# A change to a kernel

A Trainium2 kernel in raw Bass. Each change is traced through the code before it is run; then its result is given, and at the end why.

## The kernel

This version passes the check below. Parts that the changes do not touch are left out, as marked.

~~~python
from contextlib import ExitStack, contextmanager
import concourse.bass as bass
from concourse import mybir
F32 = mybir.dt.float32
R32 = mybir.dt.float32r
I32 = mybir.dt.int32
ALU = mybir.AluOpType
ACT = mybir.ActivationFunctionType
AX = mybir.AxisListType
P = 128
D = 256
H = D // P
N = 3125
TP = 125
NT = N // TP
GT = 5
NG = NT // GT
# ... lines 18 to 21 left out
RW = 100
RR = NCH // RW
# ... lines 24 to 46 left out
    def link(self, engine, instruction):
        self(instruction)
        engine.wait_ge(self.sem, self.value)
# ... lines 50 to 67 left out
NE = 8
# ... lines 69 to 80 left out
UG = RR
UB = 2
# ... lines 83 to 93 left out
F_RET = F_MOE + NUN * MT
F_FFN1 = F_RET + NG * 2 * 4
Y_MOE = NT
Y_EXP = Y_MOE + NT
Q_MOE = NG
Q_ROWS = Q_MOE
# ... lines 100 to 117 stand in the diff
Y_AGG = Y_RET + NT
G_RING = 6
# ... lines 120 to 122 left out
def build(nc, ctx, a, out):
# ... lines 124 to 246 left out
    g_base, g_slot, g_node, g_first, g_end = [sb(k, [RW, 1], F32, s1) for k in ("g_base", "g_slot", "g_node", "g_first", "g_end")]
# ... lines 248 to 355 left out
    lg = sb("lg", [TP, NT, NE], F32, s6)
# ... lines 357 to 414 left out
    fraw = sb("fraw", [P, 3 * H, D], F32, s9)
    be5 += [sb("be51", [BR, 2, D], R32, s9), sb("be52", [BR, 1, D], R32, s9)]
    fw = [[sb(f"fw0{k}", [P, 3 * H, D], R32, s9) for k in range(2)], []]
# ... lines 418 to 422 left out
    fw[1].append(sb("fw11", [P, 3 * H, D], R32, s9))
# ... lines 424 to 434 left out
    d_banks = [pa[:, 0], pa[:, 1], pa[:, 2]]
# ... lines 436 to 446 stand in the diff
        if m == first_of(m):
# ... lines 448 to 450 left out
        F_B[m], F = F, F + 2
        Y_ADDS.append(Y_ADDS[-1] + SUB[UNIT_LIST[m][2]][1])
    R_A, R_B = {}, {}
    F = F_RET
    for m in range(2 * NG):
        if m == 0:
            R_A[m], F = F, F + 2
        if m + 1 < 2 * NG:
# ... lines 459 to 467 stand in the diff
        return range(SUB[m % 2][1] - 1)
# ... lines 469 to 484 stand in the diff
    def chunk_used(k):
        n, c = divmod(k, UG)
# ... lines 487 to 498 stand in the diff
    ret_banks = [pg[:, 0], pt[:, 0]]
# ... lines 500 to 503 left out
    def tile_bank(m, i):
        return tile_ring[(y_unit(m) - y_unit(first_of(m)) + i) % len(tile_ring)]
    def up_bank(m, F):
        return up_ring[(F - F_A[first_of(m)]) % len(up_ring)]
# ... lines 508 to 557 left out
    def hi_lo_products(ps, lhs, rhs, first=True, last=True):
# ... lines 559 to 610 left out
    def _(sp):
# ... lines 612 to 616 left out
        part = E - full * row
# ... lines 618 to 621 left out
        def edge_rows(to, flat, first, n, at=0, size=row, k=1):
# ... lines 623 to 645 left out
        edge_rows(attrs, flat_attr, full, 1, 0, part, k=2)
# ... lines 647 to 694 left out
        for k, (l, g) in enumerate(slots):
# ... lines 696 to 701 left out
            for i in range(MSG_SLOT[g]):
                if i == 2 and g == NG - 1 and l + 1 < NL:
                    sp.wait_ge(s["up_ps"], F_LAYER * (l + 1))
                    up_load(l + 1)
                    sp.wait_ge(s["act_used"], F_LAYER * (l + 1) + 4)
# ... lines 707 to 793 left out
                sp.dma_start(to, of).then_inc(s[f"t1_st{t % GT}"], 16)
        p9(gwf[:, :, :], a["L1_ffn_Wr"].rearrange("(h p) e -> p h e", p=P))
        p9(lgb[:, :], a["L1_ffn_br"].rearrange("(o e) -> o e", o=1).to_broadcast([TP, NE]))
        def expert_loads(w):
            if w:
                sp.wait_ge(s["f_split"], w)
# ... lines 800 to 807 stand in the diff
        sp.wait_ge(s["dve7"], 3)
# ... lines 809 to 820 stand in the diff
    def _(pool):
        me = Tally(s["pool_w"])
# ... lines 823 to 831 left out
        me(nc.gpsimd.affine_select(out=ident[:, :], in_=ident[:, :], compare_op=ALU.not_equal, fill=1.0,
                                   base=0, pattern=[[-1, P]], channel_multiplier=1))
        bl = blocks[:, :].rearrange("p (b e) -> p b e", e=32)
        me(nc.gpsimd.affine_select(out=bl, in_=bl, compare_op=ALU.is_ge, fill=0.0,
                                   base=0, pattern=[[-32, 4], [0, 32]], channel_multiplier=1))
        me.join(pool)
        me(nc.gpsimd.affine_select(out=bl, in_=bl, compare_op=ALU.is_ge, fill=0.0,
                                   base=31, pattern=[[32, 4], [0, 32]], channel_multiplier=-1))
# ... lines 840 to 878 left out
        for part in range(2):
# ... lines 880 to 906 left out
        def ones_column(n):
            b = n % MSG_RING
            pool.wait_ge(s[f"msg_ld{b}"], past.get(f"msg_ld{b}", 0) + 16 * (n // MSG_RING + 1))
# ... lines 910 to 939 left out
        me(nc.gpsimd.affine_select(out=tri[:, :, :], in_=tri[:, :, :], compare_op=ALU.is_ge, fill=0.0,
                                   base=-1, pattern=[[1, NE], [-1, NE]], channel_multiplier=0))
        me(nc.gpsimd.affine_select(out=um[:, :], in_=um[:, :], compare_op=ALU.is_ge, fill=0.0,
                                   base=-1, pattern=[[1, TP]], channel_multiplier=-1))
# ... lines 944 to 998 left out
        def fetch_groups(groups):
            for k in range(groups.start * UG, groups.stop * UG):
                if k >= UB * UG:
                    pool.wait_ge(*chunk_used(k - UB * UG))
                n, c = divmod(k, UG)
                at = edge_group(n) * UG + c
                pool.indirect_dma_start(out=x_rows[:, n % UB, c, :].bitcast(F32), out_offset=None, in_=table1,
                                        in_offset=bass.IndirectOffsetOnAxis(ap=srcT[:, at:at + 1], axis=0)
                                        ).then_inc(s[f"rw{k % (UB * UG)}"], 16)
# ... lines 1008 to 1011 left out
        def row_root(h):
            t = TILES[h]
# ... lines 1014 to 1016 left out
        def head_roots(first, end):
            for n in range(first, end + 2):
                if n - 2 >= first:
                    row_root(n - 2)
                if n < end:
# ... lines 1022 to 1031 stand in the diff
        me.link(pool, nc.gpsimd.tensor_tensor(bo_raw[:, :], bo_raw[:, :], bo_up[:, 1:2].to_broadcast([BR, D]), ALU.mult))
        me.link(pool, nc.gpsimd.tensor_tensor(bo_hi[:, :].bitcast(F32), bo_hi[:, :].bitcast(F32), bo_up[:, 2:3].to_broadcast([BR, D]), ALU.mult))
        me.link(pool, nc.gpsimd.tensor_tensor(bo_raw[:, :], bo_raw[:, :], bo_hi[:, :].bitcast(F32), ALU.add))
        for i, b in enumerate(be5):
            n = min(2, GT - 2 * i)
            me(nc.gpsimd.tensor_tensor(b[:, :, :], bo_raw[:, :].unsqueeze(1).to_broadcast([BR, n, D]),
# ... lines 1038 to 1045 stand in the diff
        def transposes(t, j, src):
            pe.wait_ge(s["hn_ready"], t + 2)
# ... lines 1048 to 1062 left out
        pe.nop().then_inc(s["act_used"], 4)
# ... lines 1064 to 1111 left out
        def up(F, f, n, lhs, rhs, parts=H, bank=None, banks=2):
# ... lines 1113 to 1116 left out
            return last.then_inc(s["up_ps"], 1)
        def down(F, f, tiles, rhs, first, last, banks=unit_banks[0]):
            pe.wait_ge(s["f_lo"], F + 3)
# ... lines 1120 to 1123 left out
            mm.then_inc(s["act_used"], 1)
# ... lines 1125 to 1136 left out
        def turn_n(l, g, p):
            G = group(l, g)
            pe.wait_ge(s["n_ap"], G * GT + sum(PAIRS[p]))
# ... lines 1140 to 1145 left out
        def turn_h(l, g, p):
            G = group(l, g)
            pe.wait_ge(s["h_ap"], G * GT + sum(PAIRS[p]))
# ... lines 1149 to 1255 left out
        def mix_down(l, g, n):
# ... lines 1257 to 1260 left out
            pe.wait_ge(s["f_lo"], G * 2 * FT + n + 3)
# ... lines 1262 to 1273 left out
            mm.then_inc(s["act_used"], 1)
# ... lines 1275 to 1373 left out
        for _ in range(9):
            nc.tensor.matmul(pt[:, 0, 0:P], ones[:, :], ones[:, :], start=True, stop=True)
        for n in range(NCG):
            b = n % 2
            pe.wait_ge(s["msg_one"], n + 1)
            for q in range(PR):
                pe.wait_ge(s["wm_ready"], 2 * n + (1 if q < 2 else 2))
                pe.wait_ge(s["ax_ready"], n * PR + q + 1)
                if n:
                    pe.wait_ge(s["win_used"], (n - 1) * PR + q + 1)
# ... lines 1384 to 1394 left out
        with pe.If(rest_flag(pe) == 1):
            pe.wait_ge(s["win_used"], NPR)
# ... lines 1397 to 1457 left out
        def expert_up(u, f):
# ... lines 1459 to 1465 left out
            last.then_inc(s["up_ps"], 1)
        def expert_down(u, f):
# ... lines 1468 to 1476 left out
            mm.then_inc(s["act_used"], 1)
# ... lines 1478 to 1482 left out
        for _ in range(12):
# ... lines 1484 to 1532 left out
        def chunk_sums(q, to):
# ... lines 1534 to 1540 left out
            last.then_inc(s["win_ps" if c == UG - 1 else "ch_used"], 1)
        def window_blocks(chunks):
            for q in chunks:
                n = q // UG
                if q % UG == 0 and n >= 2:
                    pe.wait_ge(s["win_used"], groups_added(n - 1))
# ... lines 1547 to 1563 left out
        for _ in range(6):
# ... lines 1565 to 1592 left out
        pe.wait_ge(s["win_used"], groups_added(W_KV))
# ... lines 1594 to 1597 left out
        def ret_b_products(m):
            n = SUB[m % 2][1] * TS
            pe.wait_ge(s["f_lo"], R_A[m] + 4)
            for f in range(2):
                up(R_B[m] + f, f, n, lambda l, k: mw[l][:, k, f * P:(f + 1) * P], lambda r, k: act_[r][:, 2 * (m % 2) + k, 0:n])
        def ret_d(m):
            g, u = divmod(m, 2)
            first, n = SUB[u]
            pe.wait_ge(s["f_lo"], R_B[m] + 4)
            pe.wait_ge(s["y_used"], 3 + Y_RET + g * GT + first)
            for i in range(n):
# ... lines 1609 to 1613 left out
                else:
                    mm.then_inc(s["act_used"], 4)
# ... lines 1616 to 1640 left out
        def gate_product(i):
            g = TILES[i * GT] // GT
            pe.wait_ge(s["t_lo"], T_FFN1 + i * GT + GT + 2)
            pe.wait_ge(s["lgt_go"], past["lgt_go"] + 2 * i)
            for u, (first, n) in enumerate(SUB):
                for k in range(H):
                    last = hi_lo_products(pa[0:NE, u, 0:n * TS], lambda l: gw[l][:, k, :],
                                          lambda r: xT[r][:, g, k, first * TS:(first + n) * TS], k == 0, k == H - 1)
                last.then_inc(s["lgt_ps"], 1)
# ... lines 1650 to 1657 stand in the diff
                                        ).then_inc(s["lg_go"], 1)
        def head(first, end):
            for n in range(first, end + 6):
                if n < end:
                    out_product(n)
                if first <= n - 4 < end:
                    turn_out(n - 4)
                if n - 6 >= first and (n - 6) % GT == GT - 1:
                    gate_product((n - 6) // GT)
                if n - 8 >= first and (n - 8) % GT == GT - 1:
                    gate_turn((n - 8) // GT)
        def unit_a(m, parts=range(2)):
            e, g, u = UNIT_LIST[m]
            w = weights_of(m)
            if m == W_FIRST[w]:
                pe.wait_ge(s["f_split"], w + 1)
            for f in parts:
                up(F_A[m] + f, f, SUB[u][1] * TS, lambda l, k: fw[w % 2][l][:, k, f * P:(f + 1) * P], lambda r, k: x_cols(g, u, k, r),
                   bank=up_bank(m, F_A[m] + f), banks=len(up_ring))
        def unit_b(m):
            e, g, u = UNIT_LIST[m]
            w = weights_of(m)
            n = SUB[u][1] * TS
            pe.wait_ge(s["f_lo"], F_A[m] + 4)
            for f in range(2):
                up(F_B[m] + f, f, n, lambda l, k: fw[w % 2][l][:, H + k, f * P:(f + 1) * P], lambda r, k: act_[r][:, 2 * u + k, 0:n],
                   bank=up_bank(m, F_B[m] + f), banks=len(up_ring))
        def unit_d(m, tiles):
            e, g, u = UNIT_LIST[m]
# ... lines 1687 to 1693 stand in the diff
                for k in range(H):
                    mm = hi_lo_products(tile_bank(m, i)[0:TP, 0:D], lambda l: actb[l][:, 2 * u + k, i * TS:i * TS + TP],
                                        lambda r: fw[w % 2][r][:, 2 * H + k, :], k == 0, k == H - 1)
                if i < SUB[u][1] - 1:
                    mm.then_inc(s["y_ps"], 1)
                else:
# ... lines 1700 to 1728 stand in the diff
                if first < m < end - 1:
                    unit_a(m + 1)
# ... lines 1731 to 1737 left out
            unit_d(end - 1, first_tiles(end - 1))
            unit_d(end - 1, last_tile(end - 1))
        stage_end(pe, 4)
    @block.scalar
    def _(act):
# ... lines 1743 to 1775 left out
        def hidden(F, f, n, func, bias, scale=1.0):
            act.wait_ge(s["up_ps"], F + 1)
            act.wait_ge(s["f_lo"], F + 1)
# ... lines 1779 to 1781 left out
            act.wait_ge(s["act_used"], F + 1)
# ... lines 1783 to 1811 left out
        def h_upper(l, g, p):
            G, (first, n) = group(l, g), PAIRS[p]
            act.wait_ge(s["h_T"], 3 * G + p + 1)
            if G:
                act.wait_ge(s["up_ps"], (G - 1) * 2 * FT + (FT, FT, 2 * FT)[p])
# ... lines 1817 to 1840 left out
        def w1_upper(l):
            act.wait_ge(*((s["w1_ld"], 16 * l) if l else (s["w1b"], 16 * NL)))
            if l:
                act.wait_ge(s["up_ps"], F_LAYER * l)
# ... lines 1845 to 1847 left out
        def w2_upper(l):
            act.wait_ge(s["w2_ld"], 16 * (l + 1))
            if l:
                act.wait_ge(s["act_used"], F_LAYER * l + 4)
# ... lines 1852 to 1902 left out
        for part in range(2):
# ... lines 1904 to 1992 left out
        for u in range(NUN):
            for f in range(MT):
                F = F_MOE + u * MT + f
                act.wait_ge(s["up_ps"], F + 1)
                act.wait_ge(s["act_used"], F + 1)
# ... lines 1998 to 2053 left out
        def unit_hidden(F, f, to, n, func, bias, scale=1.0, free=None, bank=None):
            act.wait_ge(s["up_ps"], F + 1)
            act.wait_ge(s["f_lo"], F + 1)
# ... lines 2057 to 2060 left out
            if free is not None:
                act.wait_ge(s["act_used"], free)
# ... lines 2063 to 2075 left out
            ret_act_b(m)
        def split_upper(w, part):
            if part == 0:
                act.wait_ge(s["f_ld0"], 32 + 48 * (w + 1))
                if w >= 2:
                    act.wait_ge(s["act_used"], d_done(W_FIRST[w - 1] - 1))
            at = slice(part * 3, part * 3 + 3)
            nc.scalar.activation(fw[w % 2][0][:, at, :], fraw[:, at, :], ACT.Copy).then_inc(s["e_ready"], 1)
        for part in range(2):
            split_upper(0, part)
        def gate_keep(i):
            act.wait_ge(s["lg_go"], i * GT)
            for u, (first, n) in enumerate(SUB):
# ... lines 2089 to 2095 stand in the diff
                    t = TILES[h]
                    act.wait_ge(s["sdr"], Q_FFN1 + h + 1)
                    if h >= GT:
                        act.wait_ge(s["t_ps"], GT + T_FFN1 + h - GT + 1)
                    nc.scalar.activation(hn[:, h % GT, :], z[:, t, :], ACT.Identity, bias=w_nr[:, t:t + 1], scale=w_rs[:, t:t + 1]
                                         ).then_inc(s["hn_ready"], 1)
                if first <= n - 5 < end:
                    h = n - 5
                    t = TILES[h]
                    act.wait_ge(s["t_ps"], GT + T_FFN1 + h + 1)
                    nc.scalar.activation(xT[0][:, t // GT, :, t % GT * TS:t % GT * TS + TP],
                                         pt[:, h % 2, 0:H * P].rearrange("p (h c) -> p h c", h=H)[:, :, 0:TP], ACT.Copy).then_inc(s["t_hi"], 1)
                if first <= n - 1 < end:
                    h = n - 1
                    t = TILES[h]
                    act.wait_ge(s["y_used"], y_head(h) + 4)
                    if h:
                        act.wait_ge(s["sq_go"], 2 * NT + h)
                    nc.scalar.activation(g_sq[:, :], g1[:, h % G_RING, :], ACT.Square, accum_out=ss[:, t:t + 1]).then_inc(s["sq_go"], 1)
                if n - 7 >= first and (n - 7) % GT == GT - 1:
                    gate_keep((n - 7) // GT)
        def load_norms(w):
            if w >= 2:
                act.wait_ge(s["gf_done"], F_B[W_FIRST[w - 1] - 1] + 4)
# ... lines 2120 to 2122 left out
        def act_a(m):
            e, g, u = UNIT_LIST[m]
            w = weights_of(m)
            n = SUB[u][1] * TS
            if m == W_FIRST[w]:
# ... lines 2128 to 2131 left out
        def act_b(m):
            e, g, u = UNIT_LIST[m]
            w = weights_of(m)
            n = SUB[u][1] * TS
            for f in range(2):
# ... lines 2137 to 2145 stand in the diff
            for m in range(first, end):
                if m + 1 < end:
                    act_a(m + 1)
# ... lines 2149 to 2155 stand in the diff
    def _(dve):
        me = Tally(s["dve_w"])
        def norm_stats(t0, src):
# ... lines 2159 to 2168 left out
        def norm_apply(q, t0, src):
            dve.wait_ge(s["sdr"], q + 1)
            me.link(dve, nc.vector.reciprocal(rstd[:, :], sd[:, :]))
            for j in range(GT):
                dve.wait_ge(s["t_ps"], t0 + j + 1)
                nc.vector.tensor_scalar(hn[:, j, :], src(j), mv[:, j, 0:1], rstd[:, j:j + 1],
                                        ALU.subtract, ALU.mult).then_inc(s["hn_ready"], 1)
# ... lines 2176 to 2178 left out
        def lower(t, j):
            dve.wait_ge(s["t_hi"], t + 3)
            nc.vector.tensor_tensor(hT[1][:, :, j, 0:TP],
                                    pt[:, j % 2, 0:H * P].rearrange("p (h c) -> p h c", h=H)[:, :, 0:TP],
                                    hT[0][:, :, j, 0:TP], ALU.subtract).then_inc(s["t_lo"], 1)
# ... lines 2184 to 2187 left out
        dve.nop().then_inc(s["f_lo"], 2)
# ... lines 2189 to 2201 left out
        nc.vector.tensor_tensor(wcat[1][:, :, :], wcf[:, :, :], wcat[0][:, :, :], ALU.subtract).then_inc(s["dve_go"], 1)
        def x_stats(g):
# ... lines 2204 to 2211 left out
            of = slice(g * GT, (g + 1) * GT)
# ... lines 2213 to 2221 left out
        def edge_bases():
# ... lines 2223 to 2229 stand in the diff
            me.link(dve, nc.vector.tensor_tensor(g_first[:, :], g_base[:, :], g_node[:, :], ALU.subtract))
            me(nc.vector.tensor_scalar(g_end[:, :], g_first[:, :], float(TP), None, ALU.add))
            me(nc.vector.tensor_scalar(g_diag[:, :], ident[0:RW, 0:RW], g_first[:, 0:1], None, ALU.mult))
        def edge_places():
            me(nc.vector.tensor_tensor(relf[:, :, :].rearrange("p (a b) e -> p a (b e)", b=2),
                                       dstf[:, :, :].rearrange("p (a b) e -> p a (b e)", b=2),
                                       basef[:, :].unsqueeze(2).to_broadcast([RW, RR // 2, 2 * CH]), ALU.subtract))
            me.link(dve, nc.vector.tensor_scalar(posf[:, :, :], dstf[:, :, :], g_node[:, 0:1], None, ALU.subtract))
        def edge_outside(part):
            if part == 0:
                me.link(dve, nc.vector.tensor_scalar(tmpf[:, :, :], relf[:, :, :], 0.0, None, ALU.is_lt))
                me.link(dve, nc.vector.scalar_tensor_tensor(flat(restf), flat(relf), float(W), flat(tmpf), ALU.is_ge, ALU.max))
# ... lines 2242 to 2284 left out
        for t in range(NT):
# ... lines 2286 to 2288 left out
            nc.vector.tensor_tensor(hT[1][:, :, t % GT, 0:TP],
                                    pt[:, t % 2, 0:H * P].rearrange("p (h c) -> p h c", h=H)[:, :, 0:TP],
                                    hT[0][:, :, t % GT, 0:TP], ALU.subtract).then_inc(s["t_lo"], 1)
# ... lines 2292 to 2316 left out
        def lower_f(F, f, n):
            dve.wait_ge(s["f_hi"], F + 3)
            nc.vector.tensor_tensor(act_[1][:, f % 4, 0:n], gf[:, f % 2, 0:n], act_[0][:, f % 4, 0:n],
                                    ALU.subtract).then_inc(s["f_lo"], 1)
        def add_y(y, k, out_ap, in_ap, F=None):
            if F is None:
                dve.wait_ge(s["y_ps"], y + 1)
            else:
                dve.wait_ge(s["act_used"], F + 5)
# ... lines 2326 to 2342 left out
        def n_stats(l, g, part):
            G, (first, n) = group(l, g), SUB[part]
            if l:
                dve.wait_ge(s["d_add"], group(l - 1, g) * GT + sum(SUB[part]))
# ... lines 2347 to 2369 left out
        def n_lower(l, g, p):
# ... lines 2371 to 2373 left out
            nc.vector.tensor_tensor(nT[1][:, :, r:r + n, 0:TP], turned(t_bank, n), nT[0][:, :, r:r + n, 0:TP], ALU.subtract).then_inc(s["n_lo"], 1)
        def q_lower(l, g, p):
# ... lines 2376 to 2378 left out
            nc.vector.tensor_tensor(rT[1][:, :, r, 0:TP], turned(t_bank, n), rT[0][:, :, r, 0:TP], ALU.subtract).then_inc(s["q_lo"], 1)
        def h_lower(l, g, p):
            J, (first, n) = 3 * group(l, g) + p, PAIRS[p]
            dve.wait_ge(s["h_hi"], J + 1)
            nc.vector.tensor_tensor(hT[1][:, :, first:first + n, 0:TP], turned(t_bank, n), hT[0][:, :, first:first + n, 0:TP],
                                    ALU.subtract).then_inc(s["h_lo"], 1)
# ... lines 2385 to 2396 left out
        def ffn_add(l, g, t):
            G, u = group(l, g), t // SUB[1][0]
            if t == sum(SUB[u]) - 1:
                dve.wait_ge(s["act_used"], G * 2 * FT + u * FT + FT + 4)
# ... lines 2401 to 2416 left out
        def k_shift(l, g):
# ... lines 2418 to 2423 left out
            if g:
# ... lines 2425 to 2428 left out
                nc.vector.tensor_tensor(kmd[:, :], old, new, ALU.subtract).then_inc(s["km_d"], 1)
            nc.vector.tensor_tensor(cm[:, :, :], ident[:, :].unsqueeze(1).to_broadcast([P, H, P]),
                                    new.unsqueeze(2).to_broadcast([P, H, P]), ALU.mult).then_inc(s["km_go"], 1)
        def k_subtract(l, g, bank=a_bank):
            G = group(l, g)
            dve.wait_ge(s["bc_ps"], G + 1)
            nc.vector.tensor_tensor(ks[:, G % 2], ks[:, G % 2], bank[0:TP, 0:D].unsqueeze(1).to_broadcast([TP, GT, D]),
                                    ALU.subtract).then_inc(s["k_sub"], 1)
# ... lines 2437 to 2441 left out
        def q_shift(l, g):
            nc.vector.tensor_tensor(by_head(g), by_head(g), wide(qm[:, :]), ALU.subtract).then_inc(s["q_sub"], 1)
# ... lines 2444 to 2463 left out
        def mix_matrix(l):
# ... lines 2465 to 2479 left out
            nc.vector.tensor_tensor(mo[1][:, :, :], b_bank.rearrange("p (h d) -> p h d", h=H), mo[0][:, :, :], ALU.subtract).then_inc(s["mo_lo"], 1)
# ... lines 2481 to 2486 left out
        def qk_lower(l):
            dve.wait_ge(s["bq_ps"], l + 1)
            nc.vector.tensor_copy(bqb[:, :], b_bank[0:TP, 0:D]).then_inc(s["bq_ev"], 1)
            for h in range(H):
                dve.wait_ge(s["wq_hi"], 2 * l + h + 1)
                nc.vector.scalar_tensor_tensor(wqk[1][:, h, :], wqkr[:, h, :], lng[:, l, 0, h:h + 1], wqk[0][:, h, :], ALU.mult, ALU.subtract).then_inc(s["wq_lo"], 1)
            dve.wait_ge(s["bq_ev"], l + 1)
        def w1_lower(l):
            for h in range(H):
                dve.wait_ge(s["w1_hi"], 2 * l + h + 1)
                nc.vector.scalar_tensor_tensor(w1[1][:, h, :], w1r[:, h, :], lng[:, l, 1, h:h + 1], w1[0][:, h, :], ALU.mult, ALU.subtract).then_inc(s["w1_lo"], 1)
        def w2_lower(l, h):
            dve.wait_ge(s["w2_hi"], 2 * l + h + 1)
            half = slice(4 * h, 4 * h + 4)
            nc.vector.tensor_tensor(w2[1][:, half, :], w2r[:, half, :], w2[0][:, 4 * h:4 * h + 4, :], ALU.subtract).then_inc(s["w2_lo"], 1)
# ... lines 2502 to 2504 left out
        def down_bias(l):
            dve.wait_ge(s["bo_ld"], 32 * (l + 1))
            me.link(dve, nc.vector.tensor_copy(b2h[:, :], b2r[:, l % 2, :]))
            nc.vector.scalar_tensor_tensor(b2x[0:2, l % 2, :], b2h[:, :], ident[0:2, 1:2], b2r[:, l % 2, :], ALU.mult, ALU.subtract).then_inc(s["b2_ready"], 1)
# ... lines 2509 to 2631 left out
        for part in range(2):
# ... lines 2633 to 2714 left out
        def add_windows(n, starts):
            for q, at in enumerate(starts):
                dve.wait_ge(s["win_ps"], n * PR + q + 1)
                if n * PR + q:
                    dve.wait_ge(s["win_used"], n * PR + q)
                nc.vector.tensor_tensor(acc[:, 0:MH, bass.ds(at, W)], acc[:, 0:MH, bass.ds(at, W)],
                                        wbank[q][0:MF + 1, 0:MH * W].rearrange("p (k n) -> p k n", k=MH),
                                        ALU.add).then_inc(s["win_used"], 1)
# ... lines 2723 to 2743 left out
        dve.wait_ge(s["win_used"], NPR)
        dve.wait_ge(s["deg_used"], past["deg_used"] + NPR)
        dve.wait_ge(s["act_go"], 2 + MH)
        dve.nop().then_inc(s["win_used"], PR)
# ... lines 2748 to 2795 left out
        def gate_softmax(n, tiles):
            part, top = lg[:, tiles, :], lgm[:, tiles]
            wide = [TP, tiles.stop - tiles.start, NE]
            me.link(dve, nc.vector.tensor_reduce(top, part, AX.X, ALU.max))
            nc.vector.tensor_tensor(part, part, top.unsqueeze(2).to_broadcast(wide), ALU.subtract).then_inc(s["ex_go"], 1)
            dve.wait_ge(s["ex_go"], n + 2)
            me.link(dve, nc.vector.tensor_reduce(top, part, AX.X, ALU.add))
            me.link(dve, nc.vector.reciprocal(top, top))
            nc.vector.tensor_tensor(part, part, top.unsqueeze(2).to_broadcast(wide), ALU.mult).then_inc(s["cw_go"], 1)
        def add_weighted(y, bank, j, t, done=None):
            if done is None:
                dve.wait_ge(s["y_ps"], y + 1)
            else:
                dve.wait_ge(s["act_used"], done)
# ... lines 2810 to 2851 left out
        nc.vector.tensor_tensor(lg6[:, :, :], lg6[:, :, :], lgm6[:, :].unsqueeze(2).to_broadcast(wide), ALU.subtract).then_inc(s["ex_go"], 1)
# ... lines 2853 to 2930 left out
        def up_lower(u, f):
            dve.wait_ge(s["us_hi"], past["us_hi"] + u * MT + f + 1)
            at = slice(f * P, (f + 1) * P)
            nc.vector.tensor_tensor(e1s[1][:, u % 2, :, at], e1[:, u % 3, :, at], e1s[0][:, u % 2, :, at], ALU.subtract).then_inc(s["us_lo"], 1)
# ... lines 2935 to 2942 left out
        def x_keep(u):
            dve.wait_ge(s["xg_T"], past["xg_T"] + u + 1)
            if u >= 2:
                dve.wait_ge(s["up_ps"], F_MOE + (u - 1) * MT)
            turned = pt[:, u % 2, :].rearrange("p (k n) -> p k n", k=H)
            me.link(dve, nc.vector.tensor_copy(xtT[0][:, u % 2], turned))
            nc.vector.tensor_tensor(xtT[1][:, u % 2], turned, xtT[0][:, u % 2], ALU.subtract).then_inc(s["xg_up"], 1)
        def keep_y(u):
            for i in range(2):
                if i == 0:
                    dve.wait_ge(s["y_ps"], Y_EXP + 2 * u + 1)
                else:
                    dve.wait_ge(s["act_used"], F_MOE + u * MT + MT + 4)
# ... lines 2956 to 3004 left out
        dve.nop().then_inc(s["f_lo"], NUN * MT)
# ... lines 3006 to 3012 left out
        def lower_rows(t):
            dve.wait_ge(s["t_hi"], T_L1 + t + 3)
            at = slice(t % GT * TS, t % GT * TS + TP)
            nc.vector.tensor_tensor(xT[1][:, t // GT, :, at], pt[:, t % 2, 0:H * P].rearrange("p (h c) -> p h c", h=H)[:, :, 0:TP],
                                    xT[0][:, t // GT, :, at], ALU.subtract).then_inc(s["t_lo"], 1)
        def table_lower(t):
            dve.wait_ge(s["tr_hi"], past["tr_hi"] + t + 1)
            nc.vector.tensor_tensor(trow1[:, t % GT, 1, :], pa[0:TP, t % 3, 0:D], trow1[:, t % GT, 0, :], ALU.subtract).then_inc(s["y_used"], 1)
# ... lines 3021 to 3055 left out
        def one_hots1(n):
            if n < NGR:
                at = edge_group(n) * UG
                nc.vector.tensor_tensor(oh1[:, n % UB], iota[:, 0:TP].unsqueeze(1).to_broadcast([P, UG, TP]),
# ... lines 3060 to 3066 stand in the diff
                    slot_i[0:1, edge_group(n):edge_group(n) + k], engines=[mybir.EngineType.DVE], min_val=0, max_val=NT - 1,
# ... lines 3068 to 3071 left out
        def add_group(n, sums):
            at, g = window_start(n), edge_group(n)
            dve.wait_ge(s["win_ps"], NPR + n + 1)
            dve.wait_ge(s["win_used"], groups_added(n))
            for k in range(2):
                to = acc1[:, k:k + NT, :][:, bass.ds(at, 1), :].rearrange("p o d -> p (o d)")
                nc.vector.scalar_tensor_tensor(to, sums, side[:, 1 - k, g:g + 1], to, ALU.mult, ALU.add).then_inc(s["win_used"], 1)
# ... lines 3079 to 3211 left out
        def unit_lower(F, to, n):
            for f in range(2):
                dve.wait_ge(s["f_hi"], F + (3 + f))
                nc.vector.tensor_tensor(to[1][:, f, 0:n], gf[:, f, 0:n], to[0][:, f, 0:n], ALU.subtract).then_inc(s["f_lo"], 1)
# ... lines 3216 to 3237 left out
        ret_add(2 * NG - 1)
        def split_lower(w, part):
            dve.wait_ge(s["e_ready"], 2 * w + part + 1)
            at = slice(part * 3, part * 3 + 3)
            low = nc.vector.tensor_tensor(fw[w % 2][1][:, at, :], fraw[:, at, :], fw[w % 2][0][:, at, :], ALU.subtract)
            if part == 1:
                low.then_inc(s["f_split"], 1)
            else:
                me(low)
        for part in range(2):
            split_lower(0, part)
        dve.wait_ge(s["y_used"], Y_AGG + 3)
        me(nc.vector.tensor_reduce(bo_of[:, :], ident[0:BR, 0:BR].rearrange("p (r j e) -> p j r e", r=3, e=NE), AX.XY, ALU.add))
        me.link(dve, nc.vector.tensor_reduce(bo_up[:, 0:1], ident[0:BR, 0:2 * GT * NE], AX.X, ALU.add))
# ... lines 3252 to 3255 left out
        def out_add(h):
            t = TILES[h]
# ... lines 3258 to 3268 left out
        def out_lower(h):
# ... lines 3270 to 3272 left out
            nc.vector.tensor_tensor(xT[1][:, t // GT, :, at], pt[:, h % 2, 0:H * P].rearrange("p (h c) -> p h c", h=H)[:, :, 0:TP],
                                    xT[0][:, t // GT, :, at], ALU.subtract).then_inc(s["t_lo"], 1)
        def logits(k):
            g = TILES[k * GT] // GT
            dve.wait_ge(s["lg_go"], (k + 1) * GT)
            nc.vector.tensor_tensor(lg[:, g * GT:(g + 1) * GT, :], pg[0:TP, 0, 0:GT * NE].rearrange("p (t e) -> p t e", e=NE),
                                    lgb[:, :].unsqueeze(1).to_broadcast([TP, GT, NE]), ALU.add).then_inc(s["cw_go"], 1)
        def head(first, end):
            for n in range(first, end + 6):
                k = n - 9 - first
                if k > 0 and k % GT == 0:
                    logits((n - 9) // GT - 1)
                if first <= n - 5 < end:
                    out_lower(n - 5)
                if n < end:
                    out_add(n)
# ... lines 3289 to 3295 stand in the diff
        def lower_b(m):
            u = UNIT_LIST[m][2]
            unit_lower(F_B[m], [x[:, 2 * u:2 * u + 2] for x in actb], SUB[u][1] * TS)
        def add_unit(m, tiles):
            e, g, u = UNIT_LIST[m]
            t0 = g * GT + SUB[u][0]
# ... lines 3302 to 3309 stand in the diff
            me(nc.vector.tensor_copy(parts[:, :, 2, :], parts[:, :, 0, :]))
            me(nc.vector.tensor_tensor(parts[:, :, 1, :], weights, parts[:, :, 0, :], ALU.subtract))
            me.join(dve)
# ... lines 3313 to 3329 stand in the diff
                    lower_a(m + 1)
                add_burst(bursts(m)[0])
                if m > first:
                    dve.wait_ge(s["y_used"], 3 + y_unit(m - 1))
                    add_unit(m - 1, first_tiles(m - 1))
                lower_b(m)
                add_burst(bursts(m)[1])
                if m > first:
# ... lines 3338 to 3344 stand in the diff
        stage_end(dve, 4)
def kernel(**inputs):
    import numpy as _np
# ... lines 3348 to 3360 left out
~~~

## The check

Each version is built for the chip and then run in the instruction-level simulator with its race detector on. The run must end, and the outputs must be finite and agree with the reference within bounds. A version can fail by a data race, a semaphore race, a deadlock, NaN or inf, wrong values, a read of memory that it has not written, or a refusal by the build. The simulator fills memory that was never written with NaN and refuses most reads of bytes that still belong to an earlier tile.

## Change 1, to the kernel above

~~~diff
--- before.py
+++ after.py
@@ -100,18 +100,21 @@
 Q_L1 = Q_ROWS + NG
 Q_FFN1 = Q_L1
 NGR = (E + UG * CH - 1) // (UG * CH)
-NGP = 60
-NGA = NGR - NGP
-W_KV = NGA - 3 * NG
-NB_LOW = 2
-LOW = NB_LOW * GT * TP
-HALVES = (tuple(range(NB_LOW, NG)), tuple(range(NB_LOW)))
-TILES = [t for half in HALVES for g in half for t in range(g * GT, (g + 1) * GT)]
-NTA = len(HALVES[0]) * GT
-UNIT_LIST = [(e, g, u) for half in HALVES for e in range(NE) for g in half for u in range(2)]
+PARTS = ((3, 4), (1, 2), (0,))
+NPT = len(PARTS)
+P_TILE = [GT * sum(len(p) for p in PARTS[:b]) for b in range(NPT + 1)]
+P_UNIT = [2 * NE * sum(len(p) for p in PARTS[:b]) for b in range(NPT + 1)]
+E_FROM = (74, 42, 0)
+E_GROUPS = [g for b in range(NPT) for g in range(E_FROM[b], E_FROM[b - 1] if b else NGR)]
+E_STARTS = [E_GROUPS.index(g) for g in E_FROM] + [NGR]
+W_KV = 17
+W_RET = 30
+W_DONE = (W_RET, 64, NGR)
+TILES = [t for part in PARTS for g in part for t in range(g * GT, (g + 1) * GT)]
+UNIT_LIST = [(e, g, u) for part in PARTS for e in range(NE) for g in part for u in range(2)]
 NM = len(UNIT_LIST)
-NMA = 2 * NE * len(HALVES[0])
-W_FIRST = [m for m, (e, g, u) in enumerate(UNIT_LIST) if g == UNIT_LIST[0 if m < NMA else NMA][1] and u == 0]
+P_OF = [b for b in range(NPT) for _ in range(P_UNIT[b + 1] - P_UNIT[b])]
+W_FIRST = [m for m, (e, g, u) in enumerate(UNIT_LIST) if g == PARTS[P_OF[m]][0] and u == 0]
 Y_TAB = Y_EXP + 2 * NUN
 Y_L1 = Y_TAB + NT
 Y_RET = Y_L1 + 2 * NT
@@ -436,11 +439,11 @@
     t_bank, a_bank, b_bank = pt[:, 0], pt[:, 1], pg[:, 0]
     def weights_of(m):
         e, g, u = UNIT_LIST[m]
-        return e if m < NMA else NE + e
+        return P_OF[m] * NE + e
     def first_of(m):
-        return 0 if m < NMA else NMA
+        return P_UNIT[P_OF[m]]
     def last_of(m):
-        return NMA - 1 if m < NMA else NM - 1
+        return P_UNIT[P_OF[m] + 1] - 1
     F_A, F_B, Y_ADDS = {}, {}, [0]
     F = F_FFN1
     for m in range(NM):
@@ -459,9 +462,9 @@
             R_A[m + 1], F = F, F + 2
         R_B[m], F = F, F + 2
     def y_head(h):
-        return Y_AGG + h + (Y_ADDS[NMA] if h >= NTA else 0)
+        return Y_AGG + h + Y_ADDS[max(P_UNIT[b] for b in range(NPT) if P_TILE[b] <= h)]
     def y_unit(m):
-        return Y_AGG + (NTA if m < NMA else NT) + Y_ADDS[m]
+        return Y_AGG + P_TILE[P_OF[m] + 1] + Y_ADDS[m]
     def d_done(m):
         return F_FFN1 + 4 + 4 * (m + 1)
     def first_tiles(m):
@@ -469,16 +472,20 @@
     def last_tile(m):
         return (SUB[m % 2][1] - 1,)
     def edge_group(n):
-        return NGP + n if n < NGA else n - NGA
+        return E_GROUPS[n]
+    KV_GROUPS = {3 + k * 22 // (W_KV - 2): k for k in range(W_KV - 2)}
     def kv_group(n):
-        return n - n // GT if n % GT != GT - 1 else None
+        return KV_GROUPS.get(n)
     def ret_bursts(m):
-        k = W_KV * UG + 6 * m
-        return range(k, k + 3), range(k + 3, k + 6)
+        first, last = [W_KV * UG + (W_RET - W_KV) * UG * i // (2 * NG) for i in (m, m + 1)]
+        at = last - (last - first) // 2
+        return range(first, at), range(at, last)
     def bursts(m):
-        k = NGA * UG + 5 * m
-        at = k + UG - m % UG
-        return (range(k, at), range(at, k + 5)) if m < NMA else (range(0), range(0))
+        if m >= P_UNIT[NPT - 1]:
+            return range(0), range(0)
+        first, last = [W_RET * UG + (NGR - W_RET) * UG * i // P_UNIT[NPT - 1] for i in (m, m + 1)]
+        at = first + (last - first) // 2
+        return range(first, at), range(at, last)
     def chunk_landed(k):
         b = k % (UB * UG)
         return s[f"rw{b}"], (8 * NUN + 16 * len(range(b, NT, 4)) if b < 4 else past.get(f"rw{b}", 0)) + 16 * (k // (UB * UG) + 1)
@@ -487,12 +494,12 @@
         return (s["win_ps"], NPR + n + 1) if c == UG - 1 else (s["ch_used"], past["ch_used"] + n * (UG - 1) + c + 1)
     def groups_added(n):
         return NPR + PR + 2 * n
-    C_SOFT = [len(HALVES[0]) + 1]
-    C_BIAS = [C_SOFT[0] + 1 + 3 * len(HALVES[0])]
-    C_SOFT.append(C_BIAS[0] + len(HALVES[1]) + 1)
-    C_BIAS.append(C_SOFT[1] + 1 + 3 * len(HALVES[1]))
-    T_BIAS = [0, 1 + 3 * len(HALVES[0])]
-    bias_items = [[(k, i) for k in range(len(half)) for i in range(3)] for half in HALVES]
+    C_SOFT, C_BIAS, T_BIAS = [], [], []
+    for part in PARTS:
+        T_BIAS.append(T_BIAS[-1] + 1 + 3 * len(PARTS[len(T_BIAS) - 1]) if T_BIAS else 0)
+        C_SOFT.append((C_BIAS[-1] if C_BIAS else 0) + len(part) + 1)
+        C_BIAS.append(C_SOFT[-1] + 1 + 3 * len(part))
+    bias_items = [[(k, i) for k in range(len(part)) for i in range(3)] for part in PARTS]
     cw_parts = hn[:, :, :].rearrange("p t d -> p (t d)")
     unit_banks = [[pa[:, i] for i in range(3)], [pt[:, i] for i in range(2)]]
     kv_banks = [pg[:, 0], pb[:, 1]]
@@ -800,8 +807,8 @@
             for k, name in enumerate(("W1", "W2", "Wo")):
                 sp.dma_start(fraw[:, k * H:(k + 1) * H, :],
                              a["L1_ffn_" + name][w % NE].rearrange("(h p) n -> p h n", p=P)).then_inc(s["f_ld0"], 16)
-        def store_half(b):
-            for g in HALVES[b]:
+        def store_part(b):
+            for g in PARTS[b]:
                 sp.wait_ge(s["y_used"], 3 + y_unit(max(m for m in range(NM) if UNIT_LIST[m][1] == g)) + SUB[1][1])
                 for to, of in by_rows(og[g], z[:, g * GT:(g + 1) * GT, :]):
                     sp.dma_start(to, of).then_inc(s["out_st"], 16)
@@ -809,12 +816,10 @@
         expert_loads(0)
         for j in range(BR // NE):
             p9(bo_raw[j * NE:(j + 1) * NE, :], a["L1_ffn_bo"])
-        for w in range(1, NE + 2):
-            expert_loads(w)
-        store_half(0)
-        for w in range(NE + 2, 2 * NE):
-            expert_loads(w)
-        store_half(1)
+        for b in range(NPT):
+            for w in range(NE * b + (2 if b else 1), min(NE * (b + 1) + 2, NE * NPT)):
+                expert_loads(w)
+            store_part(b)
         sp.wait_ge(s["out_st"], 32 * NG)
         stage_end(sp, 4)
     @block.gpsimd
@@ -1022,10 +1027,10 @@
                     out_root(n)
         for j in range(GT):
             pool.wait_ge(s[f"t1_st{j}"], 32 * NG)
-        fetch_groups(range(NGA + UB))
+        fetch_groups(range(W_DONE[0] + UB))
         pool.wait_ge(s["act_used"], F_FFN1 + 4)
         me.link(pool, nc.gpsimd.memset(w_half[:, :], -0.5))
-        head_roots(0, NTA)
+        head_roots(P_TILE[0], P_TILE[1])
         pool.wait_ge(s["cwg_in"], 1)
         pool.wait_ge(s["p9_ld"], 32 + 16 * (12 + BR // NE))
         me.link(pool, nc.gpsimd.tensor_copy(bo_hi[:, :], bo_raw[:, :]))
@@ -1038,8 +1043,9 @@
                                        bo_of[:, 2 * i:2 * i + n].unsqueeze(2).to_broadcast([BR, n, D]), ALU.mult))
         me.join(pool)
         pool.nop().then_inc(s["const"], 1)
-        fetch_groups(range(NGA + UB, NGR))
-        head_roots(NTA, NT)
+        for b in range(1, NPT):
+            fetch_groups(range(W_DONE[b - 1] + UB, min(W_DONE[b] + UB, NGR)))
+            head_roots(P_TILE[b], P_TILE[b + 1])
         stage_end(pool, 4)
     @block.tensor
     def _(pe):
@@ -1650,8 +1656,9 @@
         def gate_turn(i):
             pe.wait_ge(s["lgt_go"], past["lgt_go"] + 2 * i + 2)
             h = i * GT
-            if h not in (0, NTA):
-                pe.wait_ge(s["cw_go"], i if h < NTA else C_BIAS[0] + (h - NTA) // GT)
+            if h not in P_TILE:
+                b = max(b for b in range(NPT) if P_TILE[b] <= h)
+                pe.wait_ge(s["cw_go"], (C_BIAS[b - 1] if b else 0) + (h - P_TILE[b]) // GT)
             for u, (first, n) in enumerate(SUB):
                 for j in range(n):
                     nc.tensor.transpose(pg[0:TP, 0, (first + j) * NE:(first + j + 1) * NE], gf[0:NE, u, j * TS:j * TS + TP], ident[0:NE, 0:NE]
@@ -1687,7 +1694,7 @@
             w = weights_of(m)
             pe.wait_ge(s["f_lo"], F_B[m] + 4)
             if m < first_of(m) + 2:
-                pe.wait_ge(s["cw_go"], C_BIAS[m >= NMA])
+                pe.wait_ge(s["cw_go"], C_BIAS[P_OF[m]])
             for i in tiles:
                 ahead = y_unit(m) + i - len(tile_ring) + 1
                 pe.wait_ge(s["y_used"], 3 + max(y_unit(first_of(m)), ahead))
@@ -1700,29 +1707,32 @@
                     mm.then_inc(s["act_used"], 4)
         def bias_sums(b):
             pe.wait_ge(s["cwg_in"], b + 2)
-            for k in range(len(HALVES[b])):
+            for k in range(len(PARTS[b])):
                 last = nc.tensor.transpose(pt[0:BR, 0, k * P:k * P + TP], cw_parts[:, k * BR:(k + 1) * BR], ident[0:TP, 0:TP])
             last.then_inc(s["cwt"], 1)
             pe.wait_ge(s["const"], 6)
             pe.wait_ge(s["cw_go"], C_SOFT[b] + 1)
             for q, (k, i) in enumerate(bias_items[b]):
                 if q == 3:
-                    unit_a(NMA * b + 1)
+                    unit_a(P_UNIT[b] + 1)
                 n = min(2, GT - 2 * i)
                 if q >= 3:
                     pe.wait_ge(s["cw_go"], C_SOFT[b] + q - 1)
                 nc.tensor.matmul(pa[0:TP, q % 3, 0:n * D], cwT[:, k, :], be5[i][:, :, :].rearrange("p t d -> p (t d)"),
                                  start=True, stop=True).then_inc(s["cwt"], 1)
+            if len(bias_items[b]) <= 3:
+                unit_a(P_UNIT[b] + 1)
         def window_burst(chunks):
             for q in chunks:
                 if q % UG == 0:
                     pe.wait_ge(s["win_used"], groups_added(q // UG - 1))
                 chunk_sums(q, burst_bank(q // UG)[0:TP, 0:D])
-        for b, (first, end) in enumerate(((0, NMA), (NMA, NM))):
-            pe.wait_ge(s["win_used"], groups_added(NGR if b else NGA))
-            head(NTA if b else 0, NT if b else NTA)
+        for b in range(NPT):
+            first, end = P_UNIT[b], P_UNIT[b + 1]
+            pe.wait_ge(s["win_used"], groups_added(W_DONE[b]))
+            head(P_TILE[b], P_TILE[b + 1])
             unit_a(first, (0,))
-            gate_turn((NT if b else NTA) // GT - 1)
+            gate_turn(P_TILE[b + 1] // GT - 1)
             unit_a(first, (1,))
             bias_sums(b)
             for m in range(first, end):
@@ -2089,7 +2099,7 @@
                 act.wait_ge(s["lgt_ps"], past["lgt_ps"] + 2 * i + u + 1)
                 nc.scalar.activation(gf[0:NE, u, 0:n * TS], pa[0:NE, u, 0:n * TS], ACT.Copy).then_inc(s["lgt_go"], 1)
         def head(first, end):
-            act.wait_ge(s["f_lo"], F_B[first_of(NM - 1) - 1] + 4 if first else F_FFN1 + 2)
+            act.wait_ge(s["f_lo"], F_B[P_UNIT[P_TILE.index(first)] - 1] + 4 if first else F_FFN1 + 2)
             for n in range(first, end + 7):
                 if first <= n - 4 < end:
                     h = n - 4
@@ -2137,9 +2147,10 @@
                 unit_hidden(F_B[m] + f, f, actb[0][:, 2 * u + f, 0:n], n, ACT.Relu, bne[:, w % 2, 3, f:f + 1], bne[:, w % 2, 2, f:f + 1],
                             d_done(m - 2) if m >= 2 else None, up_bank(m, F_B[m] + f))
         act.wait_ge(s["bn_go"], 3)
-        for b, (first, end) in enumerate(((0, NMA), (NMA, NM))):
-            head(NTA if b else 0, NT if b else NTA)
-            half = lg[:, HALVES[b][0] * GT:(HALVES[b][-1] + 1) * GT, :]
+        for b in range(NPT):
+            first, end = P_UNIT[b], P_UNIT[b + 1]
+            head(P_TILE[b], P_TILE[b + 1])
+            half = lg[:, PARTS[b][0] * GT:(PARTS[b][-1] + 1) * GT, :]
             act.wait_ge(s["ex_go"], 3 + 2 * b)
             nc.scalar.activation(half, half, ACT.Exp).then_inc(s["ex_go"], 1)
             act_a(first)
@@ -2149,7 +2160,7 @@
                 act_b(m)
                 w = weights_of(m)
                 part = m - W_FIRST[w]
-                if part in (0, 1) and w + 1 < 2 * NE:
+                if part in (0, 1) and w + 1 < NPT * NE:
                     split_upper(w + 1, part)
         stage_end(act, 4)
     @block.vector
@@ -2223,7 +2234,9 @@
             me(nc.vector.tensor_scalar(basef[:, :], dstf[:, 0:RR:2, 0], 0.0, float(N - 1), ALU.max, ALU.min))
             me.link(dve, nc.vector.tensor_scalar(g_base[:, :], dstf[:, 0, 0:1], 0.0, float(N - 1), ALU.max, ALU.min))
             me(nc.vector.tensor_scalar(g_thr[:, :], iota[0:RW, 1:NT], float(TP), None, ALU.mult))
-            me.link(dve, nc.vector.tensor_scalar(g_base[0:NGP, :], g_base[0:NGP, :], float(LOW - TP), None, ALU.min))
+            for b in range(NPT - 1):
+                me.link(dve, nc.vector.tensor_scalar(g_base[0:E_FROM[b], :], g_base[0:E_FROM[b], :],
+                                                     float((PARTS[b + 1][-1] + 1) * GT * TP - TP), None, ALU.min))
             me.link(dve, nc.vector.tensor_tensor(g_cmp[:, :], g_base[:, :].to_broadcast([RW, NT - 1]), g_thr[:, :], ALU.is_ge))
             me.link(dve, nc.vector.tensor_reduce(g_slot[:, :], g_cmp[:, :], AX.X, ALU.add))
             me.link(dve, nc.vector.tensor_scalar(g_node[:, :], g_slot[:, :], float(TP), None, ALU.mult))
@@ -3060,7 +3073,8 @@
                                         posT[:, at:at + UG].unsqueeze(2).to_broadcast([P, UG, TP]), ALU.is_equal).then_inc(s["o1_ready"], 1)
         starts = {}
         def window_start(n):
-            first, end = (0, NGA) if n < NGA else (NGA, NGR)
+            b = max(b for b in range(NPT) if E_STARTS[b] <= n)
+            first, end = E_STARTS[b], E_STARTS[b + 1]
             if (n - first) % 10 == 0:
                 k = min(10, end - n)
                 regs = nc.values_load_multi_w_load_instructions(
@@ -3289,7 +3303,7 @@
                 if first <= n - 2 < end:
                     out_rows(n - 2)
             logits(end // GT - 1)
-            dve.wait_ge(s["cw_go"], C_SOFT[first > 0] - 1)
+            dve.wait_ge(s["cw_go"], C_SOFT[P_TILE.index(first)] - 1)
         def lower_a(m):
             u = UNIT_LIST[m][2]
             unit_lower(F_A[m], a_slots(u), SUB[u][1] * TS)
@@ -3302,8 +3316,8 @@
             for i in tiles:
                 add_weighted(y_unit(m) + i, tile_bank(m, i), e, t0 + i, d_done(m) if i == SUB[u][1] - 1 else None)
         def bias_adds(b):
-            n = len(HALVES[b])
-            weights = lg[:, HALVES[b][0] * GT:(HALVES[b][-1] + 1) * GT, :].rearrange("p (k t) e -> p k (t e)", t=GT)
+            n = len(PARTS[b])
+            weights = lg[:, PARTS[b][0] * GT:(PARTS[b][-1] + 1) * GT, :].rearrange("p (k t) e -> p k (t e)", t=GT)
             parts = cw_parts[:, 0:n * BR].rearrange("p (k r c) -> p k r c", r=3, c=GT * NE)
             dve.wait_ge(s["cw_go"], C_SOFT[b])
             me.link(dve, nc.vector.tensor_copy(parts[:, :, 0, :].bitcast(R32), weights))
@@ -3313,17 +3327,18 @@
             dve.nop().then_inc(s["cwg_in"], 1)
             dve.wait_ge(s["cwt"], T_BIAS[b] + 1)
             nc.vector.tensor_copy(cwT[:, 0:n, :], pt[0:BR, 0, 0:n * P].rearrange("p (k c) -> p k c", c=P)[:, :, 0:TP]).then_inc(s["cw_go"], 1)
-            lower_a(NMA * b)
+            lower_a(P_UNIT[b])
             for q, (k, i) in enumerate(bias_items[b]):
                 n = min(2, GT - 2 * i)
-                t = HALVES[b][k] * GT + 2 * i
+                t = PARTS[b][k] * GT + 2 * i
                 dve.wait_ge(s["cwt"], T_BIAS[b] + 2 + q)
                 nc.vector.tensor_tensor(z[:, t:t + n, :], z[:, t:t + n, :], pa[0:TP, q % 3, 0:n * D].rearrange("p (t d) -> p t d", d=D),
                                         ALU.add).then_inc(s["cw_go"], 1)
             dve.wait_ge(s["cw_go"], C_BIAS[b])
-        for b, (first, end) in enumerate(((0, NMA), (NMA, NM))):
-            head(NTA if b else 0, NT if b else NTA)
-            gate_softmax(2 + 2 * b, slice(HALVES[b][0] * GT, (HALVES[b][-1] + 1) * GT))
+        for b in range(NPT):
+            first, end = P_UNIT[b], P_UNIT[b + 1]
+            head(P_TILE[b], P_TILE[b + 1])
+            gate_softmax(2 + 2 * b, slice(PARTS[b][0] * GT, (PARTS[b][-1] + 1) * GT))
             bias_adds(b)
             for m in range(first, end):
                 if m + 1 < end:
@@ -3338,7 +3353,7 @@
                     add_unit(m - 1, last_tile(m - 1))
                 w = weights_of(m)
                 part = m - W_FIRST[w]
-                if part in (0, 1) and w + 1 < 2 * NE:
+                if part in (0, 1) and w + 1 < NPT * NE:
                     split_lower(w + 1, part)
             add_unit(end - 1, first_tiles(end - 1))
             add_unit(end - 1, last_tile(end - 1))
~~~

### Trace

1. The hunks in order.
- Constants: HALVES becomes PARTS = ((3,4),(1,2),(0,)). New P_TILE, P_UNIT, E_FROM, E_GROUPS, E_STARTS, W_KV=17, W_RET=30, W_DONE, P_OF, W_FIRST.
- `weights_of`, `first_of`, `last_of`, `y_head`, `y_unit`: indices of weights, up/tile rings and `y_used` counts.
- `edge_group`, `kv_group`, `ret_bursts`, `bursts`: schedule of the window chunks.
- C_SOFT, C_BIAS, T_BIAS, bias_items: `cw_go` and `cwt` counts.
- SP: `store_part` and the order of `expert_loads` into `fraw`.
- Pool: `fetch_groups` and `head_roots` by part.
- PE: `gate_turn`, `unit_d`, `bias_sums` and the main loop.
- ACT: head wait, main loop, `split_upper` bound.
- DVE: clamps on `g_base`, `window_start`, head wait, `bias_adds`, main loop, `split_lower` bound.

2. Constants. The old bursts end at NGR*UG with 48 units of 5 chunks from (NGR-60)*UG, so 60*UG = 240 and UG = 4. P_TILE = [0,10,20,25]. P_UNIT = [0,32,64,80], NM = 80. P_OF has 32 zeros, 32 ones and 16 twos. The value of E is left out, so NGR is not known; 98 would fit the fractions and is used below only as an example. W_FIRST holds units with u==0 and g equal to the part's first group: 0,4,...,28, then 32,...,60, then 64,66,...,78. That is 24 entries, and `weights_of` runs 0..23, so its indexing closes.

3. Do the y counts stay contiguous? `y_head(10)` = Y_AGG+10+Y_ADDS[32], and `y_unit(31)` plus its tiles ends at Y_AGG+10+Y_ADDS[32]. `y_head(20)` = Y_AGG+20+Y_ADDS[64], and `y_unit(63)` ends there as well. `y_unit(64)` = Y_AGG+25+Y_ADDS[64], right after the last head. Closed.

4. Is the edge order well formed? E_GROUPS is 74..NGR-1, 42..73, 0..41; with 98 groups E_STARTS is [0,24,56,98]. `window_start` loads at most 10 slots and cuts each load at a segment end, so a run of `edge_group(n)` to `+k` never crosses a jump. W_DONE[0]=30 is at least 24 and W_DONE[1]=64 at least 56. Closed for that count.

5. Are the clamps legal? Rows 0:74 are clamped to 3*625-125 = 1750, then rows 0:42 to 500. Both slices start at partition 0, and each is `me.link`ed, which waits on the write before the next. Windows end at 1875 and 625, the ends of groups 2 and 0. Closed by the `me.link` in the loop.

6. Bursts. `ret_bursts` covers 68..120 in ten steps of 5 or 6 chunks. `bursts` covers 120..392 over 64 units, 4.25 per unit, and unit 32 begins at 256 = 64*4, which is W_DONE[1]. No group is open at the heads. Could a burst wait on an addition that follows it? `window_burst` at chunk 4n waits for `groups_added(n-1)`, so group n-2, whose last chunk is 4n-5. Bursts hold two or three chunks, so that chunk lies at least two bursts earlier. The body of `add_burst` is left out, so this rests only on spacing; no fault shows.

7. `kv_group` yields k = 0..14 at n = 3..23, with W_KV-2 = 15 groups. The loop that uses it, and who does the other two groups, is left out. Nothing is concluded.

8. Pool. `fetch_groups(range(32))` waits at most for group 29's chunks, done in the retention stage before the first head. The next range is 32..65; group 65 waits for group 63, consumed by unit 31. The third range is 66..97. Closed by W_DONE[1] = 64.

9. Bias counts. C_SOFT = [3, 13, 22], C_BIAS = [10, 20, 26], T_BIAS = [0, 7, 14]. Part 0: two `logits`, one softmax, one `cwT` copy, six adds make 10. Part 2: one, one, one and three make 6, so 26. With three items `q == 3` never comes, but the added `if len(bias_items[b]) <= 3` issues `unit_a(65)`. Closed.

10. `fraw` reloads. SP issues `expert_loads` 1..9, store, 10..17, store, 18..23, store. Is load 17 obtainable before store 1? It waits for `f_split` 17, that is the low split of weights 16, made at units 60 and 61 in part 1. Store 1 waits only for part 1's units, and load 18 waits for `f_split` 18. Closed on SP's side.

11. The splitting cadence, followed with part 1. Weights w=8 own units 32..35. `split_upper(9,0)` and `split_lower(9,0)` come at the end of unit 32's iteration, part 1 at the end of unit 33's. The first use of weights 9 is `unit_a(36)`, met by ACT as `act_a(36)` in the iteration of m=35. Both splits are issued two iterations before. Closed for parts 0 and 1.

12. Part 2 has one group, so each weight owns two units. w=16 owns 64 and 65; weights 17 begin with unit 66. Where is weights 17's second half split? `part = m - W_FIRST[w]` gives 1 at m=65, so `split_upper(17,1)` on ACT and `split_lower(17,1)` on DVE stand at the end of iteration 65. Where is unit 66 first consumed? ACT begins iteration 65 with `if m + 1 < end: act_a(m + 1)`, which is `act_a(66)`, since 66 < 80. DVE begins it with `lower_a(m + 1)`, which is `lower_a(66)`.

13. Can those pass first? PE's `unit_a(66)` holds `if m == W_FIRST[w]: pe.wait_ge(s["f_split"], w + 1)`; W_FIRST[17] = 66, so it waits for 18. The only printed increment is `low.then_inc(s["f_split"], 1)` in `split_lower` with part 1, one per weight: weights 0..16 give 17, and the eighteenth is `split_lower(17,1)`.

14. That increment is behind `lower_a(66)` on DVE. `unit_lower` does `dve.wait_ge(s["f_hi"], F + (3 + f))` with F = F_A[66], so it needs ACT's upper half of the hidden layer of unit 66. It also needs `e_ready` 2*17+2 = 36, which `split_upper(17,1)` supplies on ACT after `act_a(66)`.

15. ACT's `act_a(66)` has its last lines left out. Could it avoid PE? `unit_hidden` begins `act.wait_ge(s["up_ps"], F + 1)`, and `up` ends with `last.then_inc(s["up_ps"], 1)`; unit 66's hidden layer can only be read from that product. Even apart from ACT, DVE needs `f_hi` for F_A[66], data that only PE's product can give. So PE waits for DVE's split, DVE waits for ACT's hidden layer, and ACT waits for PE's product, with its own half of the split queued behind. Engines run separate streams joined only by semaphores, as the Trainium skill's page on the big picture states; nothing else supplies the count.

16. Does any other path raise `f_split`? SP's `expert_loads` only waits on it. Did the old second half meet the same? It had groups 0 and 1, four units per weight, so the splits at parts 0 and 1 preceded the prefetch at part 3. The one-group part removes that slack.

17. Ranking. The ring of step 15 is certain on every schedule: unit 66 can never start, so the last part stops at its second expert. Steps 7 and the hidden `add_burst` could hold something earlier, but no printed line shows a fault there. The forecast is a hang in part 2.

Verdict before the run: it deadlocks (chance of passing: 3 in 100).

### Result

The version deadlocked.

~~~text
DeadlockException: Deadlock detected!
simulate(): machine quiescent with 7 timeline(s) still parked — deadlock:
  Core 0: DVE waits for ACT, ACT waits for PE, PE waits for DVE.
  The program has branches, so an instruction said to be still to come may never run.
  Core 0: DVE is stuck at I-48308 (TensorTensor, kernel.py:3229): f_hi (Sem142) is 752 and must be >= 753. ACT I-34051 (Activation, kernel.py:2073) would add 1, but comes 2 instructions after I-34048, where ACT is stuck; 57 more instructions would add to it.
  Core 0: ACT is stuck at I-34048 (EventSemaphore, just before kernel.py:2069): up_ps (Sem140) is 750 and must be >= 751. PE I-25599 (Matmult, kernel.py:567) would add 1, but comes 6 instructions after I-25593, where PE is stuck; 57 more instructions would add to it.
  Core 0: PE is stuck at I-25593 (EventSemaphore, just before kernel.py:567): f_split (Sem252) is 17 and must be >= 18. DVE I-48324 (TensorTensor, kernel.py:3256) would add 1, but comes 9 instructions after I-48308, where DVE is stuck; 6 more instructions would add to it.
  Core 0: SP is stuck at I-1025 (DMACopy, kernel.py:808): f_split (Sem252) is 17 and must be >= 18. DVE I-48324 (TensorTensor, kernel.py:3256) would add 1, but comes 9 instructions after I-48308, where DVE is stuck; 6 more instructions would add to it.
  Core 0: PL is stuck at I-48563 (UnconditionalBranch, just after kernel.py:1021): stage (Sem100) is 16 and must be >= 20. SP I-1052 (Drain, just after kernel.py:814) would add 1, but comes 20 instructions after I-1025, where SP is stuck; 3 more instructions would add to it.
~~~

## Trying a fix

Steps 12 to 15 found it: DVE's `f_hi` 752 of 753, ACT's `up_ps` 750 of 751 and PE's `f_split` 17 of 18 are that ring. Both splits must precede unit 66's prefetch, so one-group parts issue both at part 0.

~~~diff
--- before.py
+++ after.py
@@ -2161,6 +2161,7 @@
                 w = weights_of(m)
                 part = m - W_FIRST[w]
-                if part in (0, 1) and w + 1 < NPT * NE:
-                    split_upper(w + 1, part)
+                for piece in range(2):
+                    if part == piece * (len(PARTS[b]) > 1) and w + 1 < NPT * NE:
+                        split_upper(w + 1, piece)
         stage_end(act, 4)
     @block.vector
@@ -3354,6 +3355,7 @@
                 w = weights_of(m)
                 part = m - W_FIRST[w]
-                if part in (0, 1) and w + 1 < NPT * NE:
-                    split_lower(w + 1, part)
+                for piece in range(2):
+                    if part == piece * (len(PARTS[b]) > 1) and w + 1 < NPT * NE:
+                        split_lower(w + 1, piece)
             add_unit(end - 1, first_tiles(end - 1))
             add_unit(end - 1, last_tile(end - 1))
~~~

Both splits of weights 17 now end iteration 64, before `act_a(66)` and `lower_a(66)`; the counts stay the same. Weights 18 wait at the end of iteration 66 for `d_done(65)`, which PE likely reaches within its own iteration 66, though those lines are left out. Back-to-back splits already occur for weights 0. The left-out norm loads, and the never simulated rest of part 2, remain the risk, a modest one. Chance of passing: 83 in 100.

The patched version passed the check.

The pass confirms that issuing both splits at part 0 of a one-group part removes the ring and that nothing behind it fails; the patched version was not run on a chip. It cures the fault and leaves the larger parts' cadence alone. It gives up spreading the two splits over two units in part 2. The forecast's "PE likely reaches" guessed at left-out lines. Another place is `unit_a`'s wait, since its product reads only the first half; that would need a count raised by the first half's low split and the wait for `f_split` moved in front of `unit_b`. So "Both splits must precede unit 66's prefetch" holds only with `unit_a`'s wait as it is written.

## Why change 1 failed

The deciding rule is in the code: each engine runs its stream in order, and a wait is met only if its supplier is not queued behind something that needs the waiter. Here the second split half stood one iteration's end too late. Before the change every weight owned at least four units, so both halves preceded the prefetch. A chip would hang as well (not run): the Trainium skill's hang page lists unsatisfiable semaphore waits.

The trace in hindsight. The forecast was right, by the right cause; steps 12 to 15 decided it. Step 11 is false in one count: "Both splits are issued two iterations before" holds for the second half only (end of iteration 33 against 35); the first, at 32, is three before. Step 6 is false where it says "at least two bursts earlier": `ret_bursts(4)` ends with chunks 91..93 and `ret_bursts(5)` begins with 94..96, so chunk 96 waits for group 22, whose last chunk, 91, lies only one burst earlier; the run still got past that point. The 58 outstanding `f_hi` increments equal two for `act_a(66)`, two for unit 65's second layer, two for unit 66's, and 52 for units 67 to 79, so the stop is at iteration 65's start. Step 4 and the counts in steps 6 and 8 rest on an assumed 98 groups; steps 6, 7 and 15 touch left-out lines. The first run shows nothing stopping it earlier there, and the patched version passed, so no second fault lay behind.

To carry over. When a change shrinks the number of units per weight set, check that each part of the next weights for which the prefetched product waits is prepared, on every engine that prepares it, before any work of that engine that needs this product.
